# A change to a kernel

A Trainium2 kernel in raw Bass. Each change is traced through the code before it is run; then its result is given, and at the end why.

## The inputs

From the reference program:

~~~python
kernel_name = 'mk_decoder_postln_d1_seqx_r8_b4dd00'
~~~

The reference program's inputs, by name, type and shape:

~~~text
x: float32 [4, 256, 256]
ctx_1024: float32 [4, 256, 128]
L0_attn_wq: float32 [2048, 256]
L0_attn_wk: float32 [2048, 256]
L0_attn_wv: float32 [2048, 256]
L0_attn_wo: float32 [256, 2048]
L0_attn_q_norm_w: float32 [128]
L0_attn_k_norm_w: float32 [128]
L0_attn_rope_cos: float32 [256, 64]
L0_attn_rope_sin: float32 [256, 64]
L0_xattn_in_proj_w: float32 [256, 128]
L0_xattn_conv_w: float32 [256, 4]
L0_xattn_conv_b: float32 [256]
L0_xattn_x_proj_w: float32 [40, 256]
L0_xattn_dt_proj_w: float32 [256, 8]
L0_xattn_dt_proj_b: float32 [256]
L0_xattn_A_log: float32 [256, 16]
L0_xattn_D: float32 [256]
L0_ffn_gate_kernel: float32 [256, 8]
L0_ffn_wi_0: float32 [8, 256, 256]
L0_ffn_wi_1: float32 [8, 256, 256]
L0_ffn_wo: float32 [8, 256, 256]
~~~

## The kernel

This version passes the check below. Parts that the changes do not touch are left out, as marked.

~~~python
from contextlib import ExitStack
import numpy as np
import concourse.bass as bass
from concourse import mybir
ALU = mybir.AluOpType
ACT = mybir.ActivationFunctionType
F32 = mybir.dt.float32
F32R = mybir.dt.float32r
I32 = mybir.dt.int32
ds = bass.ds
P = 128
B, T, D = 4, 256, 256
N = B * T
NT = T // P
KD = D // P
HEADS, DH = 16, 128
G = 4
GROUPS = HEADS // G
GW = G * DH
DM, DI, DS, DC, DR = 128, 256, 16, 4, 8
NC = DI // P
E, M = 8, 256
KM = M // P
CAP = 50.0
RMS_EPS, LN_EPS = 1e-6, 1e-5
CAP_SCALE = DH ** -0.5 / CAP
MAGIC = float(0x5F3759DF)
HI, LO = 0, 1
K, Q, V = 0, 1, 2
FILLS = [(K, 0), (Q, 0), (K, 1), (Q, 1), (V, 0), (V, 1)]
NF = len(FILLS)
K_TURN, O_TURN, Q_TURN, Y_TURN, TURNS, EVACS, FIRST = 0, 2, 4, 6, 7, 6, 4
NEWTON = 3
CHAIN = 3 + 3 * NEWTON
def build(nc, xT, x, wkqv, woT, qw, kw, cosT, sinT, ctxT, in_projT, channels, x_projT,
          dt_projT, gate, experts, out):
    with ExitStack() as ctx:
        def sb(name, shape, dt=F32):
            return ctx.enter_context(nc.sbuf_tensor(name, shape, dt))
        def sem(name):
            return ctx.enter_context(nc.semaphore(name))
        bank = [ctx.enter_context(nc.psum_tensor(f"bank{i}", [P, 512], F32)) for i in range(8)]
        proj, turn, score = bank[0:2], bank[2:4], bank[4:6]
        pv_bank, bc_bank = bank[6], bank[7]
        ident = sb("ident", [P, P])
# ... lines 46 to 51 left out
        xhl = sb("xhl", [P, 2, KD, N], F32R)
# ... lines 53 to 66 left out
        rz = sb("rz", [P, 2, NT])
        o_s = sb("o_s", [P, NT, GW])
        oT = sb("oT", [P, G, T])
        y_acc = sb("y_acc", [P, B, NT, D])
        xn = sb("xn", [P, B, NT, D])
# ... lines 72 to 80 left out
        delta = sb("delta", [P, NC, N])
        du = sb("du", [P, NC, N])
        y_m = sb("y_m", [P, NC, N])
# ... lines 84 to 88 left out
        gate_s = sb("gate_s", [P, KD, E])
        bn = sb("bn", [P, B * NT, 6])
        mv = sb("mv", [P, B * NT, 2])
        ln_r = sb("ln_r", [P, B * NT])
        lx = sb("lx", [P, B * NT])
        lt = sb("lt", [P, B * NT])
        gl = sb("gl", [P, B * NT, E])
        rank = sb("rank", [P, E])
        g1 = sb("g1", [P, B * NT, E])
        g2 = sb("g2", [P, B * NT, E])
        oh1 = sb("oh1", [P, B * NT, E])
        cwt = sb("cwt", [P, B * NT, E])
        m1 = sb("m1", [P, B * NT])
        m2 = sb("m2", [P, B * NT])
        mr = sb("mr", [P, B * NT])
        w1 = sb("w1", [P, B * NT])
        w2 = sb("w2", [P, B * NT])
# ... lines 106 to 109 left out
        one_p = xn[:, :, :, :].rearrange("p b t d -> p (b t d)").rearrange("p (c n) -> p c n", c=NC)
        wq_raw = wraw[:, :].rearrange("p (x k n) -> p x k n", x=3, k=KD)
        wq_hl = whl[:, :, :].rearrange("p h (x k n) -> p h x k n", x=3, k=KD)
# ... lines 113 to 120 stand in the diff
        s_zeroed, s_inw, s_chan, s_small, s_x, s_tab, s_wo = (sem(n) for n in (
            "zeroed", "in_proj_loaded", "channels_loaded", "small_loaded", "x_loaded", "tables_loaded", "wo_loaded"))
        s_ctx = [sem(f"ctx_loaded{half}") for half in range(2)]
        s_wraw = [sem(f"raw_loaded{x}") for x in range(3)]
        s_xn = sem("xn_loaded")
        s_eraw = [sem(f"expert_loaded{p}") for p in range(2)]
# ... lines 127 to 134 left out
        s_whi, s_split = sem("w_high"), [sem(f"w_split{x}") for x in range(3)]
        s_proj, s_copied, s_squared, s_stat, s_scaled = (sem(n) for n in (
            "projected", "proj_copied", "squared", "norm_step", "q_scaled"))
        s_turned, s_evac, s_yadd, s_scores, s_tanh, s_exp, s_masked = (sem(n) for n in (
            "turned", "turn_copied", "y_added", "scored", "tanh_done", "exp_done", "masked"))
        s_pv, s_rz, s_onorm = sem("pv_done"), sem("z_inverted"), sem("o_normed")
# ... lines 141 to 152 stand in the diff
        @block.sync
        def _(sp):
            sp.dma_start(in_w[:, :], in_projT).then_inc(s_inw, 16)
            for half in range(2):
                at = slice(half * 512, (half + 1) * 512)
                sp.dma_start(ctx_s[:, at], ctxT[:, at]).then_inc(s_ctx[half], 16)
# ... lines 159 to 170 left out
            with sp.Fori(0, GROUPS - 1) as i:
                for x_ in range(3):
                    sp.wait_ge(s_split[x_], i + 1)
                    src = wkqv[ds(i + 1, 1), x_].rearrange("o (k p) n -> p (o k) n", p=P)
# ... lines 175 to 179 left out
            for e in range(2):
                sp.dma_start(wf_raw[:, e].rearrange("p m k n -> p (m k) n"),
                             experts[e].rearrange("(a p) n -> p a n", p=P)).then_inc(s_eraw[e], 16)
            with sp.Fori(0, E // 2 - 1) as i:
                for p in range(2):
# ... lines 185 to 195 stand in the diff
                for n, (s, m) in enumerate(pairs):
                    pe.matmul(dst, s[HI], m[HI], start=n == 0, stop=False)
                    pe.matmul(dst, s[HI], m[LO], start=False, stop=False)
                    last = pe.matmul(dst, s[LO], m[HI], start=False, stop=n == len(pairs) - 1)
                return last
# ... lines 201 to 285 left out
            def project_out(i, n):
                for t in range(NT):
                    for h in range(G):
                        w = wo_s[:, ds(i * G + h, 1), :].rearrange("p o n -> p (o n)")
# ... lines 290 to 296 stand in the diff
                evacs = U * EVACS + FIRST
                def ahead(f):
                    if f >= 2 and after:
                        fill(U + 1, (u + 1) % B, f, first if f == 4 else None)
                    if f < 2 and after2:
                        if f == 0 and u == 0:
# ... lines 303 to 309 stand in the diff
                values(U, u, 0)
# ... lines 311 to 316 left out
                if after:
                    pe.wait_ge(s_evac, evacs)
                    turn_k(U + 1, 0, n0 + K_TURN)
                    pe.wait_ge(s_yadd, U + 1)
                    turn_k(U + 1, 1, n0 + K_TURN + 1)
                ahead(5)
# ... lines 323 to 328 stand in the diff
                    pe.wait_ge(s_evac, evacs + (K_TURN + 2))
                    turn_o(U, 1, n0 + O_TURN + 1)
                else:
                    turn_o(U, 0, n0)
                    pe.wait_ge(s_yadd, U + 1)
                    turn_o(U, 1, n0 + 1)
                ahead(1)
                if after:
                    for t in range(NT):
# ... lines 338 to 347 stand in the diff
            pe.wait_ge(s_const, 1)
# ... lines 349 to 357 left out
            with pe.Fori(0, GROUPS - 1) as i:
# ... lines 359 to 410 stand in the diff
                    if not (last_pair and q == 3):
                        nq = (q + 1) % 4
# ... lines 413 to 419 stand in the diff
        def _(act):
            def copy_proj(U, par, f):
                part, t = FILLS[f]
                act.wait_ge(s_proj, U * NF + (f + 1))
# ... lines 424 to 508 left out
            def softcap(U, u, h):
                act.wait_ge(s_scores, U * 4 + (h + 1))
                act.activation(pT[:, h, 0:T], score[h % 2][:, 0:T], ACT.Tanh, scale=rs[:, u % 2, 0, h:h + 1])
                act.activation(pT[:, h, T:T + P], score[h % 2][:, T:T + P], ACT.Tanh,
                               scale=rs[:, u % 2, 2, h:h + 1]).then_inc(s_tanh, 1)
# ... lines 514 to 516 left out
            def decay(U, u, j):
                if u == 2 and j == 0:
                    act.wait_ge(s_delta, 2)
                act.wait_ge(s_scan, U * 4 + (j + 1))
                for c in range(NC):
# ... lines 522 to 528 stand in the diff
                    if f >= 2 and after:
                        copy_proj(U + 1, (u + 1) % 2, f)
                    if f < 2 and after2:
                        copy_proj(U + 2, u % 2, f)
                softcap(U, u, 0)
                exps(U, 0)
                softcap(U, u, 1)
                exps(U, 1)
                ahead(2)
                softcap(U, u, 2)
                exps(U, 2)
                ahead(3)
                decay(U, u, 1)
                softcap(U, u, 3)
                exps(U, 3)
                ahead(4)
                if after:
                    if u == B - 1:
                        act.wait_ge(s_fcur, i + 2)
                    copy_k(0, n0 + K_TURN, count + K_TURN)
                    copy_k(1, n0 + K_TURN + 1, count + (K_TURN + 1))
# ... lines 550 to 555 stand in the diff
                    copy_turned(oT, t, n0 + k, count + k)
                if after:
                    for t in range(NT):
                        copy_turned(qT, t, n0 + Q_TURN + t, count + (Q_TURN + t))
                ahead(1)
                if after:
# ... lines 562 to 567 stand in the diff
            copy_proj(1, 1, 0)
# ... lines 569 to 574 left out
            with act.Fori(0, GROUPS - 1) as i:
# ... lines 576 to 591 stand in the diff
            def high(S, par, m):
                act.wait_ge(s_h, S * 2 + (m + 1))
                act.activation(h_hl[par][:, HI, m, :], h32[:, par, m, :], ACT.Copy).then_inc(s_hhi, 1)
            def step(S, par):
                silu(S, 0)
# ... lines 597 to 609 stand in the diff
                for tap in range(1, DC):
                    for c in range(NC):
                        n = 2 * half + c
                        src = bank[2 + n][:, :].rearrange("p (b t) -> p b t", b=2)[:, :, 0:T - tap]
                        acc = y_m[:, c, half * 512:(half + 1) * 512].rearrange("p (b t) -> p b t", b=2)[:, :, tap:T]
# ... lines 615 to 644 left out
            def chain_steps(x, y, t, first, final, s, at):
                steps = [first]
                steps.append(lambda: dve.tensor_scalar(t.bitcast(I32), x.bitcast(I32), 1, None, ALU.logical_shift_right))
                steps.append(lambda: dve.tensor_scalar(y.bitcast(I32), t.bitcast(I32), -1.0, MAGIC, ALU.mult, ALU.add))
                for k in range(NEWTON):
                    dst = final if k == NEWTON - 1 else y
                    steps.append(lambda: dve.tensor_tensor(t, y, y, ALU.mult))
                    steps.append(lambda: dve.scalar_tensor_tensor(out=t, in0=t, scalar=-0.5, in1=x, op0=ALU.mult, op1=ALU.mult))
                    steps.append(lambda dst=dst: dve.scalar_tensor_tensor(out=dst, in0=t, scalar=1.5, in1=y, op0=ALU.add, op1=ALU.mult))
                for n, make in enumerate(steps):
                    if n:
                        dve.wait_ge(s, at + n)
                    make().then_inc(s, 1)
                    yield
            def norm_factors(U, par):
                c2 = CAP_SCALE ** 2
                def first():
                    dve.wait_ge(s_squared, U * 4 + 4)
                    dve.tensor_scalar(nx[:, 1::2, :], ss[:, 1::2, :], 1.0 / DH, RMS_EPS, ALU.mult, ALU.add)
                    return dve.tensor_scalar(nx[:, 0::2, :], ss[:, 0::2, :], 1.0 / (DH * c2), RMS_EPS / c2, ALU.mult, ALU.add)
                return chain_steps(nx[:, :, :], ny[:, :, :], nt[:, :, :], first, rs[:, par], s_stat, U * CHAIN)
            def run(steps, n=CHAIN):
                for _ in range(n):
                    next(steps, None)
# ... lines 669 to 727 left out
            def invert_z(U, h):
                dve.wait_ge(s_pv, U * 4 + (h + 1))
                z = pv_bank[:, :].rearrange("p (t c) -> p t c", t=NT)[:, :, DH:DH + 1]
                dve.reciprocal(rz[:, h % 2, :].rearrange("p (t o) -> p t o", o=1), z).then_inc(s_rz, 1)
            def norm_o(U, h):
                dve.wait_ge(s_rz, U * 4 + (h + 1))
# ... lines 734 to 740 stand in the diff
                    if f >= 2 and after:
                        squares_of(U + 1, f)
                    if f < 2 and after2:
                        squares_of(U + 2, f)
                def weights(part, at):
                    if splits and u == B - 2:
                        dve.wait_ge(s_copied, (U + 1) * NF + at)
                        if part == Q:
# ... lines 749 to 780 stand in the diff
                scan_in(U, u, 2)
                run(nf)
# ... lines 783 to 787 left out
                if splits and u == B - 1:
                    group_columns(i + 1)
# ... lines 790 to 795 stand in the diff
                                  turn[n_y % 2][:, :], ALU.add).then_inc(s_yadd, 1)
            dve.wait_ge(s_fac, 3)
            dve.tensor_scalar(f_cur[:, :], f_s[:, 0:G], 1.0, None, ALU.mult).then_inc(s_fcur, 1)
# ... lines 799 to 827 left out
            dve.wait_ge(s_du[0], 1)
# ... lines 829 to 939 stand in the diff
                dve.tensor_tensor(h32[:, par, m, :], sg[:, m, :], bank[2 * m + 1][:, :], ALU.mult).then_inc(s_h, 1)
            def low(S, par, m):
# ... lines 942 to 983 stand in the diff
            pool.memset(ident[:, :], 0.0)
# ... lines 985 to 1026 left out
            at = slice(512, N)
            pool.wait_ge(s_drop, 2)
            pool.tensor_tensor(du[:, :, at], du[:, :, at], one_p[:, :, at], ALU.subtract).then_inc(s_log1p[1], 1)
# ... lines 1030 to 1042 stand in the diff
                if more:
# ... lines 1044 to 1049 stand in the diff
            with pool.Fori(0, GROUPS - 1) as i:
# ... lines 1051 to 1057 stand in the diff
    a = {k.replace("L0_", ""): np.asarray(v) for k, v in inputs.items()}
# ... lines 1059 to 1093 left out
~~~

## The check

Each version is built for the chip and then run in the instruction-level simulator with its race detector on. The run must end, and the outputs must be finite and agree with the reference within bounds. A version can fail by a data race, a semaphore race, a deadlock, NaN or inf, wrong values, a read of memory that it has not written, or a refusal by the build. The simulator fills memory that was never written with NaN and refuses most reads of bytes that still belong to an earlier tile. The race detector takes semaphore waits and drains, with what follows from them, as order. Queue order serves between TensorE's matmuls and transposes, except in the row-tile case below; on another engine it does not order a compute instruction's write after an earlier compute instruction's read, whatever the distance. It also counts as data races, when nothing orders them, two engines on one PSUM bank and 32-partition quadrant, reads included; two matmuls from different row tiles of one tiling mode into one bank and quadrant; and two Pool instructions in which different Q7 cores both read or both write the same 16 partitions, the cores being counted from each operand's start partition. A wait on an engine's compute instruction covers its earlier compute instructions. Most reads of SBUF or PSUM bytes last written under another tensor's name are refused, padding included.

## Change 1, to the kernel above

~~~diff
--- before.py
+++ after.py
@@ -113,8 +113,8 @@
         wf_raw = wraw[:, :].rearrange("p (s m k n) -> p s m k n", s=2, m=3, k=KD)
         wf_hl = whl[:, :, :].rearrange("p h (s m k n) -> p h s m k n", s=2, m=3, k=KD)
         x2T = u_s
-        tanh_s = delta[:, :, :].rearrange("p c n -> p (c n)").rearrange("p (b t d) -> p b t d", b=B, t=NT)
-        gated = du[:, :, :].rearrange("p c n -> p (c n)").rearrange("p (b c l) -> p b c l", b=B, c=NC)
+        gate_in = delta
+        gated = du
         sg = dA[:, :, :, :].rearrange("p s c t -> p s (c t)")
         h_hl = [xd_hl[:, :, :].rearrange("p h (m n) -> p h m n", m=KM), h_odd[:, :, :, :]]
         h32 = qk[:, :, :].rearrange("p (r m) n -> p r m n", r=2)
@@ -141,12 +141,15 @@
         s_fcur, s_ystart = sem("score_factors"), sem("y_started")
         s_cur, s_bc, s_bcfree, s_dA, s_dbu, s_scan, s_ysum = (sem(n) for n in (
             "group_columns", "bc_spread", "bc_used", "dA_ready", "dbu_ready", "scanned", "y_summed"))
-        s_mid, s_tg, s_gt, s_x2, s_x2T, s_x2c, s_logit, s_ge = (sem(n) for n in (
-            "mid_step", "tanh_gate", "gated_turned", "x2_ready", "x2_turned", "x2_copied", "logits", "gate_exp"))
+        s_radd, s_mid, s_gate, s_gt, s_tg, s_x2, s_x2T, s_x2c, s_logit = (sem(n) for n in (
+            "x_added", "x1_ready", "gate_ready", "gated", "gated_turned", "x2_ready", "x2_turned", "x2_copied", "logits"))
+        s_a, s_b, s_c = ([sem(f"{n}{b}") for b in range(B)] for n in ("norm1_step", "norm2_step", "norm3_step"))
+        s_gd, s_ge, s_rank = sem("logit_gap"), sem("gap_exp"), sem("rank_made")
+        s_route = [sem(f"router_step{half}") for half in range(2)]
         s_x2hi, s_x2hl, s_ehi, s_esplit = sem("x2_high"), sem("x2_split"), sem("expert_high"), sem("expert_split")
         s_h0, s_h1, s_sg, s_h, s_hhi, s_hlo, s_out, s_outfree = (sem(n) for n in (
             "h0_done", "h1_done", "silu_done", "h_ready", "h_high", "h_low", "out_done", "out_added"))
-        s_store, s_fin, s_own = sem("stored"), sem("normed"), sem("dve_step")
+        s_store, s_fin = sem("stored"), sem("normed")
         block = ctx.enter_context(nc.Block())
         def bcast(ap, shape):
             return ap.broadcast_to(shape)
@@ -185,11 +188,10 @@
                     sp.wait_ge(s_esplit, i * 2 + (p + 1))
                     src = experts[ds(i * 2 + (2 + p), 1)].rearrange("o (a p) n -> p (o a) n", p=P)
                     sp.dma_start(wf_raw[:, p].rearrange("p m k n -> p (m k) n"), src).then_inc(s_eraw[p], 16)
-            for half in range(2):
-                sp.wait_ge(s_fin, half + 1)
-                sp.dma_start(out.rearrange("(b t p) d -> p b t d", p=P, t=NT)[:, 2 * half:2 * half + 2],
-                             xn[:, 2 * half:2 * half + 2]).then_inc(s_store, 16)
-            sp.wait_ge(s_store, 32)
+            for b in range(B):
+                sp.wait_ge(s_fin, b + 1)
+                sp.dma_start(out.rearrange("(b t p) d -> p b t d", p=P, t=NT)[:, b], xn[:, b]).then_inc(s_store, 16)
+            sp.wait_ge(s_store, 16 * B)
         @block.tensor
         def _(pe):
             def three_pass(dst, pairs):
@@ -290,7 +292,51 @@
                         last = pe.matmul(turn[n % 2][:, t * D:(t + 1) * D], oT[:, h, t * P:(t + 1) * P], w,
                                          start=h == 0, stop=h == G - 1)
                 last.then_inc(s_turned, 1)
-            def unit(i, u, after, after2):
+            gate_bank, x2_bank = [score[0], score[0], score[0], pv_bank], [score[1], proj[1], bc_bank, bc_bank]
+            logit_bank = [score[1], pv_bank]
+            def turn_gated(b):
+                pe.wait_ge(s_gt, b + 1)
+                for l in range(NT):
+                    for c in range(NC):
+                        last = pe.transpose(gate_bank[b][:, l * DI + c * P:l * DI + (c + 1) * P],
+                                            gated[:, c, b * T + l * P:b * T + (l + 1) * P], ident[:, :])
+                last.then_inc(s_tg, 1)
+            def turn_x2(b):
+                pe.wait_ge(s_x2, b + 1)
+                for k in range(KD):
+                    for t in range(NT):
+                        last = pe.transpose(x2_bank[b][:, k * T + t * P:k * T + (t + 1) * P],
+                                            xn[:, b, t, k * P:(k + 1) * P], ident[:, :])
+                last.then_inc(s_x2T, 1)
+            def logits(half):
+                pe.wait_ge(s_x2c, 2 * half + 2)
+                for n in range(4 * half, 4 * half + 4):
+                    for k in range(KD):
+                        last = pe.matmul(logit_bank[half][:, n * E:(n + 1) * E], x2T[:, k, n * P:(n + 1) * P],
+                                         gate_s[:, k, :], start=k == 0, stop=k == KD - 1)
+                last.then_inc(s_logit, 1)
+            def hidden(S, e, slot, half, ms=range(KM)):
+                if half == 0:
+                    pe.wait_ge(s_esplit, e + 1)
+                for m in ms:
+                    if not (isinstance(S, int) and S == 0):
+                        pe.wait_ge(s_h, S * 2 + (m - 1))
+                    for w, s_done in ((0, s_h0), (1, s_h1)):
+                        pairs = [((wf_hl[:, HI, slot, w, k, m * P:(m + 1) * P], wf_hl[:, LO, slot, w, k, m * P:(m + 1) * P]),
+                                  (xhl[:, HI, k, half * 512:(half + 1) * 512], xhl[:, LO, k, half * 512:(half + 1) * 512]))
+                                 for k in range(KD)]
+                        three_pass(bank[2 * m + w][:, :], pairs).then_inc(s_done, 1)
+            def down(S, slot, par):
+                pe.wait_ge(s_hlo, S * 2 + 2)
+                for r in range(2):
+                    pe.wait_ge(s_outfree, S * 2 + (r + 1))
+                    for t in range(2):
+                        at = (2 * r + t) * P
+                        pairs = [((h_hl[par][:, HI, m, at:at + P], h_hl[par][:, LO, m, at:at + P]),
+                                  (wf_hl[:, HI, slot, 2, m, :], wf_hl[:, LO, slot, 2, m, :])) for m in range(KM)]
+                        last = three_pass(bank[4 + r][:, t * D:(t + 1) * D], pairs)
+                    last.then_inc(s_out, 1)
+            def unit(i, u, after, after2, ending=False):
                 U = i * B + u
                 first, second = (i + 1 if u == B - 1 else None), (i + 1 if u == B - 2 else None)
                 n0 = TURNS * u
@@ -303,7 +349,11 @@
                             pe.wait_ge(s_xsplit, 2 * KD)
                         fill(U + 2, (u + 2) % B, f, second)
                 spread(U, i, u, 0)
+                if ending and u >= 2:
+                    pe.wait_ge(s_b[u - 2], 1)
                 scores(U, 0)
+                if ending and u == 3:
+                    pe.wait_ge(s_x2hi, 1)
                 scores(U, 1)
                 ahead(2)
                 scores(U, 2)
@@ -323,6 +373,9 @@
                 values(U, u, 3)
                 spread(U, i, u, 2)
                 ahead(0)
+                if ending and u == 3:
+                    pe.wait_ge(s_copied, U * NF + NF)
+                    turn_x2(1)
                 if after:
                     pe.wait_ge(s_evac, evacs + (K_TURN + 1))
                     turn_o(U, 0, n0 + O_TURN)
@@ -338,10 +391,16 @@
                         pe.wait_ge(s_evac, evacs + (O_TURN + t + 1))
                         turn_q(U + 1, t, n0 + Q_TURN + t)
                 spread(U, i, u, 3)
+                if ending and u >= 1:
+                    pe.wait_ge(s_tanh, U * 4 + 4)
+                    if u == 2:
+                        turn_x2(0)
+                    turn_gated(u - 1)
                 if after:
                     pe.wait_ge(s_evac, evacs + (Q_TURN + 1))
                     project_out(i, n0 + Y_TURN)
                 else:
+                    logits(0)
                     pe.wait_ge(s_evac, evacs + 2)
                     project_out(i, n0 + 2)
             pe.wait_ge(s_z, 1)
@@ -359,52 +418,26 @@
                 for u in range(B):
                     unit(i, u, True, True)
             for u in range(B):
-                unit(GROUPS - 1, u, u < B - 1, u < B - 2)
-            for b in range(B):
-                pe.wait_ge(s_gt, b + 1)
-                for l in range(NT):
-                    for c in range(NC):
-                        last = pe.transpose(bank[b % 4][:, l * DI + c * P:l * DI + (c + 1) * P],
-                                            gated[:, b, c, l * P:(l + 1) * P], ident[:, :])
-                last.then_inc(s_tg, 1)
-            for b in range(B):
-                pe.wait_ge(s_x2, b + 1)
-                for k in range(KD):
-                    for t in range(NT):
-                        last = pe.transpose(bank[b % 4][:, k * T + t * P:k * T + (t + 1) * P],
-                                            xn[:, b, t, k * P:(k + 1) * P], ident[:, :])
-                last.then_inc(s_x2T, 1)
-            for b in range(B):
-                pe.wait_ge(s_x2c, b + 1)
-                for t in range(NT):
-                    at = b * T + t * P
-                    for k in range(KD):
-                        last = pe.matmul(bank[7][:, (b * NT + t) * E:(b * NT + t + 1) * E], x2T[:, k, at:at + P],
-                                         gate_s[:, k, :], start=k == 0, stop=k == KD - 1)
-            last.then_inc(s_logit, 1)
-            def hidden(S, e, slot, half):
-                if half == 0:
-                    pe.wait_ge(s_esplit, e + 1)
-                for m in range(KM):
-                    if not (isinstance(S, int) and S == 0):
-                        pe.wait_ge(s_h, S * 2 + (m - 1))
-                    for w, s_done in ((0, s_h0), (1, s_h1)):
-                        pairs = [((wf_hl[:, HI, slot, w, k, m * P:(m + 1) * P], wf_hl[:, LO, slot, w, k, m * P:(m + 1) * P]),
-                                  (xhl[:, HI, k, half * 512:(half + 1) * 512], xhl[:, LO, k, half * 512:(half + 1) * 512]))
-                                 for k in range(KD)]
-                        three_pass(bank[2 * m + w][:, :], pairs).then_inc(s_done, 1)
-            def down(S, slot, par):
-                pe.wait_ge(s_hlo, S * 2 + 2)
-                for r in range(2):
-                    pe.wait_ge(s_outfree, S * 2 + (r + 1))
-                    for t in range(2):
-                        at = (2 * r + t) * P
-                        pairs = [((h_hl[par][:, HI, m, at:at + P], h_hl[par][:, LO, m, at:at + P]),
-                                  (wf_hl[:, HI, slot, 2, m, :], wf_hl[:, LO, slot, 2, m, :])) for m in range(KM)]
-                        last = three_pass(bank[4 + r][:, t * D:(t + 1) * D], pairs)
-                    last.then_inc(s_out, 1)
+                unit(GROUPS - 1, u, u < B - 1, u < B - 2, True)
+            pe.wait_ge(s_x2hl, 2)
+            hidden(0, 0, 0, 0, [0])
+            pe.wait_ge(s_yadd, GROUPS * B + 1)
+            hidden(0, 0, 0, 0, [1])
+            pe.wait_ge(s_bcfree, GROUPS * B * 4 + 1)
+            hidden(1, 1, 1, 0)
+            turn_x2(2)
+            turn_gated(3)
+            down(0, 0, 0)
+            down(1, 1, 1)
+            pe.wait_ge(s_x2hi, 3)
+            turn_x2(3)
+            logits(1)
             pe.wait_ge(s_x2hl, B)
-            hidden(0, 0, 0, 0)
+            hidden(2, 0, 0, 1)
+            down(2, 0, 0)
+            hidden(3, 1, 1, 1)
+            hidden(4, 2, 0, 0)
+            down(3, 1, 1)
             def experts_pair(i, last_pair):
                 for q in range(4):
                     S = i * 4 + q
@@ -413,7 +446,7 @@
                         e = i * 2 + ((q + 1) // 2)
                         hidden(S + 1, e, nq // 2, nq % 2)
                     down(S, q // 2, q % 2)
-            with pe.Fori(0, E // 2 - 1) as i:
+            with pe.Fori(1, E // 2 - 1) as i:
                 experts_pair(i, False)
             experts_pair(E // 2 - 1, True)
         @block.scalar
@@ -522,7 +555,21 @@
                     last = act.activation(dA[:, j % 2, c, :], delta[:, c, u * T:(u + 1) * T], ACT.Exp,
                                           scale=a_cur[:, c, j:j + 1])
                 last.then_inc(s_dA, 1)
-            def unit(i, u, after, after2):
+            x2_bank = [score[1], proj[1], bc_bank, bc_bank]
+            def gate(b):
+                act.wait_ge(s_mid, b + 1)
+                act.activation(gate_in[:, :, b * T:(b + 1) * T], y_acc[:, b], ACT.Silu).then_inc(s_gate, 1)
+            def copy_x2(b):
+                at = slice(b * T, (b + 1) * T)
+                src = x2_bank[b][:, :].rearrange("p (k t) -> p k t", k=KD)
+                act.wait_ge(s_x2T, b + 1)
+                act.activation(x2T[:, :, at], src, ACT.Copy).then_inc(s_x2c, 1)
+                act.activation(xhl[:, HI, :, at], src, ACT.Copy).then_inc(s_x2hi, 1)
+            def gap_exp(half):
+                n = slice(4 * half, 4 * half + 4)
+                act.wait_ge(s_gd, half + 1)
+                act.activation(w1[:, n], m2[:, n], ACT.Exp).then_inc(s_ge, 1)
+            def unit(i, u, after, after2, ending=False):
                 U = i * B + u
                 n0, count = TURNS * u, U * TURNS + FIRST
                 def ahead(f):
@@ -550,6 +597,10 @@
                 decay(U, u, 2)
                 ahead(5)
                 decay(U, u, 3)
+                if ending and u >= 1:
+                    gate(u - 1)
+                if ending and u == 3:
+                    copy_x2(1)
                 ahead(0)
                 for t in range(NT):
                     k = (O_TURN if after else 0) + t
@@ -562,6 +613,8 @@
                     if u == B - 1:
                         act.wait_ge(s_cur, i + 2)
                     decay(U + 1, (u + 1) % B, 0)
+                if ending and u == 2:
+                    copy_x2(0)
             act.wait_ge(s_fcur, 1)
             for t in range(NT):
                 copy_k(t, t, t)
@@ -576,16 +629,7 @@
                 for u in range(B):
                     unit(i, u, True, True)
             for u in range(B):
-                unit(GROUPS - 1, u, u < B - 1, u < B - 2)
-            for b in range(B):
-                act.wait_ge(s_mid, b + 1)
-                act.activation(tanh_s[:, b], y_acc[:, b], ACT.Tanh, scale=0.5).then_inc(s_tanh, 1)
-            for b in range(B):
-                act.wait_ge(s_x2T, b + 1)
-                act.activation(x2T[:, :, b * T:(b + 1) * T], bank[b % 4][:, :].rearrange("p (k t) -> p k t", k=KD),
-                               ACT.Copy).then_inc(s_x2c, 1)
-            act.wait_ge(s_ge, 1)
-            act.activation(w1[:, :], m2[:, :], ACT.Exp).then_inc(s_ge, 1)
+                unit(GROUPS - 1, u, u < B - 1, u < B - 2, True)
             def silu(S, m):
                 act.wait_ge(s_h0, S * 2 + (m + 1))
                 act.activation(sg[:, m, :], bank[2 * m][:, :], ACT.Silu).then_inc(s_sg, 1)
@@ -597,13 +641,32 @@
                 silu(S, 1)
                 high(S, par, 0)
                 high(S, par, 1)
-            with act.Fori(0, E // 2) as i:
+            gap_exp(0)
+            act.wait_ge(s_scan, GROUPS * B * 4 + 2)
+            silu(0, 0)
+            silu(0, 1)
+            high(0, 0, 0)
+            high(0, 0, 1)
+            gate(3)
+            silu(1, 0)
+            silu(1, 1)
+            copy_x2(2)
+            high(1, 1, 0)
+            high(1, 1, 1)
+            copy_x2(3)
+            gap_exp(1)
+            step(2, 0)
+            step(3, 1)
+            with act.Fori(1, E // 2) as i:
                 for q in range(4):
                     step(i * 4 + q, q % 2)
         @block.vector
         def _(dve):
             dve.memset(xp_w[:, :, :], 0.0)
             dve.memset(dt_w[:, :], 0.0).then_inc(s_zeroed, 1)
+            for e in range(E):
+                last = dve.memset(rank[:, e:e + 1], float(E - e))
+            last.then_inc(s_rank, 1)
             dve.memset(rz[:, :, :], 0.0).then_inc(s_scan, 2)
             dve.wait_ge(s_chan, 16)
             for half in range(2):
@@ -734,7 +797,102 @@
                 o = pv_bank[:, :].rearrange("p (t c) -> p t c", t=NT)[:, :, 0:DH]
                 dve.tensor_tensor(o_s[:, :, h * DH:(h + 1) * DH], o,
                                   bcast(rz[:, h % 2, :].rearrange("p (t o) -> p t o", o=1), [P, NT, DH]), ALU.mult).then_inc(s_onorm, 1)
-            def unit(i, u, after, after2, splits):
+            def layer_norm(buf, b, s_step, at, s_done):
+                n = slice(NT * b, NT * (b + 1))
+                if at:
+                    dve.wait_ge(s_step, at)
+                for t in range(NT):
+                    last = dve.bn_stats(bn[:, NT * b + t, :], buf[:, b, t, :])
+                last.then_inc(s_step, 1)
+                yield
+                dve.wait_ge(s_step, at + 1)
+                for t in range(NT):
+                    last = dve.bn_aggr(mv[:, NT * b + t, :], bn[:, NT * b + t, :])
+                last.then_inc(s_step, 1)
+                yield
+                def first():
+                    dve.wait_ge(s_step, at + 2)
+                    return dve.tensor_scalar(lx[:, n], mv[:, n, 1], LN_EPS, None, ALU.add)
+                yield from chain_steps(lx[:, n], ln_r[:, n], lt[:, n], first, ln_r[:, n], s_step, at + 2)
+                dve.wait_ge(s_step, at + 2 + CHAIN)
+                for t in range(NT):
+                    m = NT * b + t
+                    last = dve.tensor_scalar(buf[:, b, t, :], buf[:, b, t, :], mv[:, m, 0:1], ln_r[:, m:m + 1],
+                                             ALU.subtract, ALU.mult)
+                last.then_inc(s_done, 1)
+                yield
+            def make_x1(b):
+                dve.wait_ge(s_radd, b + 1)
+                yield from layer_norm(y_acc, b, s_a[b], 0, s_mid)
+            def make_x2(b):
+                src = (pv_bank if b == 3 else score[0])[:, :].rearrange("p (t d) -> p t d", t=NT)
+                dve.wait_ge(s_tg, b + 1)
+                dve.tensor_tensor(xn[:, b], y_acc[:, b], src, ALU.add).then_inc(s_b[b], 1)
+                yield
+                yield from layer_norm(xn, b, s_b[b], 1, s_x2)
+            AX = mybir.AxisListType.X
+            def router(half):
+                n, NTL, done = slice(4 * half, 4 * half + 4), 4, s_route[half]
+                a, o1, r1, r2, c = gl[:, n, :], oh1[:, n, :], g1[:, n, :], g2[:, n, :], cwt[:, n, :]
+                b1, b2, br, v1, v2 = m1[:, n], m2[:, n], mr[:, n], w1[:, n], w2[:, n]
+                src = (pv_bank if half else score[1])[:, 4 * half * E:(4 * half + 4) * E]
+                rank_w = bcast(rank[:, :].rearrange("p (o e) -> p o e", o=1), [P, NTL, E])
+                def wide(col):
+                    return bcast(col.rearrange("p (n o) -> p n o", o=1), [P, NTL, E])
+                dve.wait_ge(s_rank, 1)
+                dve.wait_ge(s_logit, half + 1)
+                steps = [
+                    lambda: dve.tensor_copy(a, src.rearrange("p (n e) -> p n e", e=E)),
+                    lambda: dve.tensor_reduce(b1, a, AX, ALU.max),
+                    lambda: dve.tensor_tensor(r1, a, wide(b1), ALU.is_equal),
+                    lambda: dve.tensor_tensor(r1, r1, rank_w, ALU.mult),
+                    lambda: dve.tensor_reduce(br, r1, AX, ALU.max),
+                    lambda: dve.tensor_tensor(o1, r1, wide(br), ALU.is_equal),
+                    lambda: dve.scalar_tensor_tensor(out=a, in0=o1, scalar=-3.0e38, in1=a, op0=ALU.mult, op1=ALU.add),
+                    lambda: dve.tensor_reduce(b2, a, AX, ALU.max),
+                    lambda: dve.tensor_tensor(r2, a, wide(b2), ALU.is_equal),
+                ]
+                for k, make in enumerate(steps):
+                    if k:
+                        dve.wait_ge(done, k)
+                    make().then_inc(done, 1)
+                    yield
+                at = len(steps)
+                dve.wait_ge(done, at)
+                dve.tensor_tensor(b2, b2, b1, ALU.subtract).then_inc(s_gd, 1)
+                dve.tensor_tensor(r2, r2, rank_w, ALU.mult).then_inc(done, 1)
+                yield
+                dve.wait_ge(done, at + 1)
+                dve.tensor_reduce(br, r2, AX, ALU.max).then_inc(done, 1)
+                yield
+                dve.wait_ge(done, at + 2)
+                dve.tensor_tensor(r2, r2, wide(br), ALU.is_equal).then_inc(done, 1)
+                yield
+                dve.wait_ge(s_ge, half + 1)
+                dve.tensor_scalar(v2, v1, 1.0, None, ALU.add).then_inc(done, 1)
+                yield
+                dve.wait_ge(done, at + 4)
+                dve.reciprocal(v2, v2).then_inc(done, 1)
+                yield
+                dve.wait_ge(done, at + 5)
+                dve.tensor_tensor(v1, v1, v2, ALU.mult).then_inc(done, 1)
+                dve.tensor_tensor(o1, o1, wide(v2), ALU.mult).then_inc(done, 1)
+                yield
+                dve.wait_ge(done, at + 6)
+                dve.tensor_tensor(r2, r2, wide(v1), ALU.mult).then_inc(done, 1)
+                yield
+                dve.wait_ge(done, at + 8)
+                dve.tensor_tensor(c, o1, r2, ALU.add).then_inc(done, 1)
+                yield
+            ROUTED = 18
+            def expert_high(p, times):
+                dve.wait_ge(s_eraw[p], times * 16)
+                dve.tensor_copy(wf_hl[:, HI, p], wf_raw[:, p]).then_inc(s_ehi, 1)
+            def mix(*streams):
+                streams = list(streams)
+                while streams:
+                    streams = [g for g in streams if next(g, g) is not g]
+            def unit(i, u, after, after2, splits, early=(), late=()):
                 U = i * B + u
                 nf = norm_factors(U + 1, (u + 1) % 2) if after else iter(())
                 def ahead(f):
@@ -749,32 +907,49 @@
                             split(i + 1, part)
                         else:
                             split_high(i + 1, part)
+                def beside(streams, n=1):
+                    for g in streams:
+                        run(g, n)
                 scan_in(U, u, 0)
+                beside(early)
                 scan(U, 0)
+                beside(early)
                 if splits and u == B - 1:
                     dve.wait_ge(s_evac, U * EVACS + FIRST)
                     dve.tensor_scalar(f_cur[:, :], f_s[:, ds(i * G + G, G)], 1.0, None, ALU.mult).then_inc(s_fcur, 1)
                 scan_out(U, 0)
+                beside(early)
                 invert_z(U, 0)
                 ahead(2)
+                beside(early)
                 norm_o(U, 0)
+                beside(early)
                 weights(K, 3)
                 ahead(3)
                 invert_z(U, 1)
                 run(nf, 1)
+                beside(early)
                 norm_o(U, 1)
                 run(nf, 1)
+                beside(early)
                 scan_in(U, u, 1)
                 run(nf, 1)
+                beside(early)
                 scan(U, 1)
                 run(nf, 1)
+                beside(early)
                 invert_z(U, 2)
                 run(nf, 1)
+                beside(early)
                 norm_o(U, 2)
+                beside(early)
                 scan_out(U, 1)
-                run(nf, 5)
+                for _ in range(5):
+                    run(nf, 1)
+                    beside(early)
                 invert_z(U, 3)
                 run(nf, 1)
+                beside(early)
                 norm_o(U, 3)
                 weights(Q, 4)
                 run(nf, 1)
@@ -790,6 +965,11 @@
                 scan_out(U, 3)
                 weights(V, 6)
                 ahead(1)
+                if not after2 and u == B - 2:
+                    dve.wait_ge(s_copied, (U + 1) * NF + NF)
+                    expert_high(0, 1)
+                    expert_high(1, 1)
+                beside(late, 3)
                 n_y = TURNS * u + (Y_TURN if after else 2)
                 dve.wait_ge(s_turned, U * TURNS + (FIRST + (Y_TURN if after else 2) + 1))
                 dve.tensor_tensor(y_acc[:, u].rearrange("p t d -> p (t d)"), y_acc[:, u].rearrange("p t d -> p (t d)"),
@@ -829,111 +1009,11 @@
             with dve.Fori(0, GROUPS - 1) as i:
                 for u in range(B):
                     unit(i, u, True, True, True)
+            x1, x2 = [make_x1(b) for b in range(B)], [make_x2(b) for b in range(B)]
             for u in range(B):
-                unit(GROUPS - 1, u, u < B - 1, u < B - 2, False)
-            own = [0]
-            def mark(ins):
-                own[0] += 1
-                ins.then_inc(s_own, 1)
-            def seen():
-                dve.wait_ge(s_own, own[0])
-            def inverse_std(lo, hi):
-                n = slice(lo, hi)
-                at = own[0]
-                steps = chain_steps(lx[:, n], ln_r[:, n], lt[:, n],
-                                    lambda: dve.tensor_scalar(lx[:, n], mv[:, n, 1], LN_EPS, None, ALU.add),
-                                    ln_r[:, n], s_own, at)
-                run(steps)
-                own[0] += CHAIN
-            def layer_norm(buf, tiles):
-                for n in tiles:
-                    last = dve.bn_stats(bn[:, n, :], buf[:, n // NT, n % NT, :])
-                mark(last)
-                seen()
-                for n in tiles:
-                    last = dve.bn_aggr(mv[:, n, :], bn[:, n, :])
-                mark(last)
-                seen()
-                inverse_std(tiles[0], tiles[-1] + 1)
-                seen()
-            def normalise(buf, n):
-                t = buf[:, n // NT, n % NT, :]
-                return dve.tensor_scalar(t, t, mv[:, n, 0:1], ln_r[:, n:n + 1], ALU.subtract, ALU.mult)
-            tiles = list(range(B * NT))
-            dve.wait_ge(s_xn, 16)
-            dve.wait_ge(s_yadd, GROUPS * B + 1)
-            for b in range(B):
-                last = dve.tensor_tensor(y_acc[:, b], y_acc[:, b], xn[:, b], ALU.add)
-            mark(last)
-            seen()
-            layer_norm(y_acc, tiles)
-            for b in range(B):
-                normalise(y_acc, 2 * b)
-                normalise(y_acc, 2 * b + 1).then_inc(s_mid, 1)
-            dve.wait_ge(s_ysum, GROUPS * B * 4 + 2)
-            for b in range(B):
-                dve.wait_ge(s_tanh, GROUPS * B * 4 + b + 1)
-                mark(dve.scalar_tensor_tensor(out=tanh_s[:, b], in0=tanh_s[:, b], scalar=1.0, in1=y_acc[:, b],
-                                              op0=ALU.add, op1=ALU.mult))
-                seen()
-                dve.scalar_tensor_tensor(out=gated[:, b], in0=y_m[:, :, b * T:(b + 1) * T], scalar=0.5, in1=tanh_s[:, b],
-                                         op0=ALU.mult, op1=ALU.mult).then_inc(s_gt, 1)
-            for b in range(B):
-                dve.wait_ge(s_tg, b + 1)
-                last = dve.tensor_tensor(xn[:, b], y_acc[:, b], bank[b % 4][:, :].rearrange("p (t d) -> p t d", t=NT), ALU.add)
-            mark(last)
-            seen()
-            layer_norm(xn, tiles)
-            for b in range(B):
-                normalise(xn, 2 * b)
-                normalise(xn, 2 * b + 1).then_inc(s_x2, 1)
-            for b in range(B):
-                at = slice(b * T, (b + 1) * T)
-                dve.wait_ge(s_x2c, b + 1)
-                dve.tensor_copy(xhl[:, HI, :, at], x2T[:, :, at]).then_inc(s_x2hi, 1)
-                dve.wait_ge(s_x2hi, b + 1)
-                dve.tensor_tensor(xhl[:, LO, :, at], x2T[:, :, at], xhl[:, HI, :, at].bitcast(F32), ALU.subtract).then_inc(s_x2hl, 1)
-            def split_expert(e_plus, p, times):
-                dve.wait_ge(s_eraw[p], times * 16)
-                dve.tensor_copy(wf_hl[:, HI, p], wf_raw[:, p]).then_inc(s_ehi, 1)
-                dve.wait_ge(s_ehi, e_plus)
-                dve.tensor_tensor(wf_hl[:, LO, p], wf_raw[:, p], wf_hl[:, HI, p].bitcast(F32), ALU.subtract).then_inc(s_esplit, 1)
-            split_expert(1, 0, 1)
-            split_expert(2, 1, 1)
-            for e in range(E):
-                last = dve.memset(rank[:, e:e + 1], float(E - e))
-            mark(last)
-            dve.wait_ge(s_logit, 1)
-            NTL = B * NT
-            def wide(col):
-                return bcast(col[:, :].rearrange("p (n o) -> p n o", o=1), [P, NTL, E])
-            rank_w = bcast(rank[:, :].rearrange("p (o e) -> p o e", o=1), [P, NTL, E])
-            AX = mybir.AxisListType.X
-            def do(ins):
-                mark(ins)
-                seen()
-            do(dve.tensor_copy(gl[:, :, :], bank[7][:, 0:NTL * E].rearrange("p (n e) -> p n e", e=E)))
-            do(dve.tensor_reduce(m1[:, :], gl[:, :, :], AX, ALU.max))
-            do(dve.tensor_tensor(g1[:, :, :], gl[:, :, :], wide(m1), ALU.is_equal))
-            do(dve.tensor_tensor(g1[:, :, :], g1[:, :, :], rank_w, ALU.mult))
-            do(dve.tensor_reduce(mr[:, :], g1[:, :, :], AX, ALU.max))
-            do(dve.tensor_tensor(oh1[:, :, :], g1[:, :, :], wide(mr), ALU.is_equal))
-            do(dve.scalar_tensor_tensor(out=gl[:, :, :], in0=oh1[:, :, :], scalar=-3.0e38, in1=gl[:, :, :], op0=ALU.mult, op1=ALU.add))
-            do(dve.tensor_reduce(m2[:, :], gl[:, :, :], AX, ALU.max))
-            do(dve.tensor_tensor(g2[:, :, :], gl[:, :, :], wide(m2), ALU.is_equal))
-            dve.tensor_tensor(m2[:, :], m2[:, :], m1[:, :], ALU.subtract).then_inc(s_ge, 1)
-            do(dve.tensor_tensor(g2[:, :, :], g2[:, :, :], rank_w, ALU.mult))
-            do(dve.tensor_reduce(mr[:, :], g2[:, :, :], AX, ALU.max))
-            do(dve.tensor_tensor(g2[:, :, :], g2[:, :, :], wide(mr), ALU.is_equal))
-            dve.wait_ge(s_ge, 2)
-            do(dve.tensor_scalar(w2[:, :], w1[:, :], 1.0, None, ALU.add))
-            do(dve.reciprocal(w2[:, :], w2[:, :]))
-            do(dve.tensor_tensor(w1[:, :], w1[:, :], w2[:, :], ALU.mult))
-            do(dve.tensor_tensor(g2[:, :, :], g2[:, :, :], wide(w1), ALU.mult))
-            do(dve.tensor_tensor(oh1[:, :, :], oh1[:, :, :], wide(w2), ALU.mult))
-            mark(dve.tensor_tensor(cwt[:, :, :], oh1[:, :, :], g2[:, :, :], ALU.add))
-            seen()
-            dve.memset(lt[:, 0:1], 0.0).then_inc(s_outfree, 2)
+                unit(GROUPS - 1, u, u < B - 1, u < B - 2, False,
+                     early=([x2[u - 2]] if u >= 2 else []) + ([x1[u - 1]] if u >= 1 else []),
+                     late=[x2[u - 1]] if u >= 1 else [])
             def make_h(S, par, m):
                 dve.wait_ge(s_sg, S * 2 + (m + 1))
                 dve.wait_ge(s_h1, S * 2 + (m + 1))
@@ -942,42 +1022,78 @@
                 dve.wait_ge(s_hhi, S * 2 + (m + 1))
                 dve.tensor_tensor(h_hl[par][:, LO, m, :], h32[:, par, m, :], h_hl[par][:, HI, m, :].bitcast(F32),
                                   ALU.subtract).then_inc(s_hlo, 1)
+            def add_row(S, half, e, r):
+                dve.wait_ge(s_out, S * 2 + (r + 1))
+                for t in range(2):
+                    n = half * 4 + 2 * r + t
+                    acc = xn[:, n // NT, n % NT, :]
+                    w = cwt[:, n, ds(e, 1)]
+                    last = dve.scalar_tensor_tensor(out=acc, in0=bank[4 + r][:, t * D:(t + 1) * D], scalar=w, in1=acc,
+                                                    op0=ALU.mult, op1=ALU.add)
+                last.then_inc(s_outfree, 1)
             def add_out(S, half, e):
                 for r in range(2):
-                    dve.wait_ge(s_out, S * 2 + (r + 1))
-                    for t in range(2):
-                        n = half * 4 + 2 * r + t
-                        acc = xn[:, n // NT, n % NT, :]
-                        w = cwt[:, n, ds(e, 1)]
-                        last = dve.scalar_tensor_tensor(out=acc, in0=bank[4 + r][:, t * D:(t + 1) * D], scalar=w, in1=acc,
-                                                        op0=ALU.mult, op1=ALU.add)
-                    last.then_inc(s_outfree, 1)
+                    add_row(S, half, e, r)
             def make(S, par):
                 make_h(S, par, 0)
                 make_h(S, par, 1)
                 low(S, par, 0)
                 low(S, par, 1)
-            make(0, 0)
+            def make_steps(S, par):
+                for m in range(KM):
+                    make_h(S, par, m)
+                    yield
+                for m in range(KM):
+                    low(S, par, m)
+                    yield
+            def add_steps(S, half, e):
+                for r in range(2):
+                    add_row(S, half, e, r)
+                    yield
+            r0, r1 = router(0), router(1)
+            for _ in range(5):
+                run(x2[2], 1)
+                run(r0, 1)
+            for _ in range(8):
+                for g in (x1[3], x2[2], r0):
+                    run(g, 1)
+            mix(x1[3], x2[2], r0, make_steps(0, 0))
+            dve.wait_ge(s_route[0], ROUTED)
+            dve.memset(rz[:, :, :], 0.0).then_inc(s_outfree, 2)
+            m1_, a0 = make_steps(1, 1), add_steps(0, 0, 0)
+            run(m1_, 2)
+            run(x2[3], 1)
+            mix(x2[3], m1_, a0)
+            add_out(1, 0, 1)
+            mix(r1)
+            dve.wait_ge(s_route[1], ROUTED)
+            make(2, 0)
+            add_out(2, 1, 0)
+            expert_high(0, 2)
+            make(3, 1)
+            make(4, 0)
+            add_out(3, 1, 1)
+            expert_high(1, 2)
             def experts_pair(i, last_pair):
                 for q in range(4):
                     S = i * 4 + q
                     if not (last_pair and q == 3):
                         make(S + 1, (q + 1) % 2)
-                    add_out(S, q % 2, i * 2 + q // 2)
+                        add_out(S, q % 2, i * 2 + q // 2)
                     if q % 2 == 1 and not last_pair:
-                        p = q // 2
-                        split_expert(i * 2 + (3 + p), p, i + 2)
-            with dve.Fori(0, E // 2 - 1) as i:
+                        expert_high(q // 2, i + 2)
+            with dve.Fori(1, E // 2 - 1) as i:
                 experts_pair(i, False)
             experts_pair(E // 2 - 1, True)
-            for half in range(2):
-                t4 = tiles[4 * half:4 * half + 4]
-                if half == 0:
-                    dve.wait_ge(s_outfree, 2 * 2 * E + 2)
-                layer_norm(xn, t4)
-                for n in t4:
-                    last = normalise(xn, n)
-                last.then_inc(s_fin, 1)
+            def last_out(r):
+                add_row(2 * E - 1, 1, E - 1, r)
+                yield
+                yield from layer_norm(xn, 2 + r, s_c[2 + r], 0, s_fin)
+            x3 = [layer_norm(xn, b, s_c[b], 0, s_fin) for b in range(2)]
+            for _ in range(3):
+                run(x3[0], 1)
+                run(x3[1], 1)
+            mix(*x3, last_out(0), last_out(1))
         @block.gpsimd
         def _(pool):
             pool.memset(y_acc[:, :, :, :], 0.0).then_inc(s_yadd, 1)
@@ -1030,13 +1146,35 @@
             pool.memset(pool_mark[:, :], 0.0).then_inc(s_ysum, 2)
             pool.wait_ge(s_delta, 2)
             pool.tensor_tensor(du[:, :, at], delta[:, :, at], u_s[:, :, at], ALU.mult).then_inc(s_du[1], 1)
-            def unit(i, u, more, splits):
+            def add_x(b):
+                pool.wait_ge(s_xn, 16)
+                pool.wait_ge(s_yadd, (GROUPS - 1) * B + b + 2)
+                pool.tensor_tensor(y_acc[:, b], y_acc[:, b], xn[:, b], ALU.add).then_inc(s_radd, 1)
+            def gate_y(b):
+                at = slice(b * T, (b + 1) * T)
+                pool.wait_ge(s_gate, b + 1)
+                pool.wait_ge(s_ysum, ((GROUPS - 1) * B + b) * 4 + 6)
+                pool.tensor_tensor(gated[:, :, at], y_m[:, :, at], gate_in[:, :, at], ALU.mult).then_inc(s_gt, 1)
+            def low_x2(b):
+                at = slice(b * T, (b + 1) * T)
+                pool.wait_ge(s_x2hi, b + 1)
+                pool.wait_ge(s_x2c, b + 1)
+                pool.tensor_tensor(xhl[:, LO, :, at], x2T[:, :, at], xhl[:, HI, :, at].bitcast(F32), ALU.subtract).then_inc(s_x2hl, 1)
+            def low_expert(e, p):
+                pool.wait_ge(s_ehi, e + 1)
+                pool.tensor_tensor(wf_hl[:, LO, p], wf_raw[:, p], wf_hl[:, HI, p].bitcast(F32), ALU.subtract).then_inc(s_esplit, 1)
+            def unit(i, u, more, splits, ending=False):
                 U = i * B + u
+                if ending and u >= 1:
+                    add_x(u - 1)
                 mask(U, 0)
                 mask(U, 1)
                 sum_y(U, u, 0)
                 mask(U, 2)
                 mask(U, 3)
+                if ending and u == 3:
+                    low_x2(0)
+                    low_expert(0, 0)
                 if splits and u == B - 2:
                     split_low(i + 1, K)
                 sum_y(U, u, 1)
@@ -1044,6 +1182,8 @@
                     scale_q(U + 1, (u + 1) % 2, 0)
                     scale_q(U + 1, (u + 1) % 2, 1)
                 sum_y(U, u, 2)
+                if ending and u >= 1:
+                    gate_y(u - 1)
                 sum_y(U, u, 3)
                 if splits and u == B - 2:
                     split_low(i + 1, V)
@@ -1051,7 +1191,16 @@
                 for u in range(B):
                     unit(i, u, True, True)
             for u in range(B):
-                unit(GROUPS - 1, u, u < B - 1, False)
+                unit(GROUPS - 1, u, u < B - 1, False, True)
+            low_x2(1)
+            add_x(3)
+            low_expert(1, 1)
+            gate_y(3)
+            low_x2(2)
+            low_x2(3)
+            with pool.Fori(1, E // 2) as i:
+                for p in range(2):
+                    low_expert(i * 2 + p, p)
 def kernel(**inputs):
     import concourse.bacc as _bacc
     from concourse.bass_utils import run_bass_kernel_spmd as _run
~~~

### Trace

1. Hunks in order.
- Aliases: `gate_in = delta`, `gated = du`, replacing reshaped views.
- Semaphores: `s_radd`, `s_gate`, per-batch `s_a`, `s_b`, `s_c`, `s_gd`, `s_rank`, `s_route`; `s_own` is dropped.
- SP: four stores on `s_fin`, one per b.
- PE: `turn_gated`, `turn_x2` and `logits` move into the last group's units and in among the first expert steps, on score, proj[1], bc_bank and pv_bank; the first expert steps are reordered, and the loop starts at i=1.
- ACT: `gate` (Silu), `copy_x2`, `gap_exp`, and a matching prologue.
- DVE: generator `layer_norm`, `make_x1`, `make_x2`, `router`, `expert_high`; a new tail with `last_out` and `x3`.
- Pool: `add_x`, `gate_y`, `low_x2`, `low_expert`.

2. Does `add_x` see finished rows? It waits `s_yadd >= 12 + b + 2`. The Pool memset gives 1 and each unit one more, so b=0 needs 14, which is unit 12. For b=3 it needs 17, after unit 15. `make_x1` waits `s_radd >= b + 1`. Closed.

3. Do the early and late streams finish on time? `make_x2` has 1+1+1+12+1 = 16 steps and `make_x1` 15. `beside(early)` is called 17 times per unit and `beside(late, 3)` gives three steps. `x2[0]` takes 3 in unit 1 and finishes at the 13th early call of unit 2, before PE's `turn_x2(0)` needs it. In unit 3 `x2[1]` finishes likewise, at a call that needs only work PE issued before `turn_x2(1)`. There is no cycle.

4. Does Silu overwrite `delta` while `decay` still reads it on the same engine? `gate(b)` waits `s_mid`, which follows `s_radd`, then unit b's `s_yadd` on DVE, after that unit's scans, which waited for the decays. Ordered by the chain. `gated` over `du` columns b waits `s_ysum >= (12+b)*4+6`, unit b's last sum given the 2 added initially.

5. Are the PSUM banks shared safely?
- score[0]: `turn_gated(u-1)` follows `s_tanh >= U*4+4`; the next `scores(U, 0)` waits `s_b[u-2] >= 1`, the DVE add that reads it.
- score[1]: `turn_x2(0)` is followed by `s_x2hi >= 1` before `scores(U, 1)` of unit 3.
- bank 1: `hidden(0)` waits `s_x2hl >= 2`, which follows `copy_x2(1)`.
- turn banks: m=1 waits `s_yadd >= 17`.
- bank 7: `turn_x2(2)` follows `s_bcfree >= 65`. Whether that count starts at 1 is decided in lines left out. `turn_x2(3)` waits `s_x2hi >= 3`.
- pv_bank: `turn_gated(3)` reaches back through `s_gt`, `s_gate`, `s_mid` to DVE after `norm_o`. `logits(1)` waits `s_x2c >= 4`, after the x2[3] add.

6. Do the router counts fit? Nine steps give 9; then r2*rank gives 10, the reduction 11, is_equal 12, w2 13, the reciprocal 14, v1 15, o1 16, r2 17 and c 18. The waits `at + 4` = 13, `at + 5` = 14, `at + 6` = 15 and `at + 8` = 17 match, and `ROUTED = 18`. `s_gd` reaches 1 then 2, matching `gap_exp`.

7. Does the prologue deadlock? ACT's `gap_exp(0)` needs router step 10, reached in the 5+8 rounds; step 13 then waits `s_ge`. `gate(3)` needs `x1[3]`, finished in the first `mix`. PE `hidden(1)` needs `s_h` 1 and 2 and `s_esplit >= 2`; Pool makes `low_expert(1, 1)` before `gate_y(3)`. `down(0)` needs `s_outfree` 1 and 2, from the memset with +2. `down(1)` needs 3 and 4, from `a0`. `hidden(4)` needs `s_esplit >= 3`, from `expert_high(0, 2)`, issued before `make(3, 1)`. No cycle is found.

8. Expert buffers: `expert_high(0, 2)` follows `add_out(2, 1, 0)`, so PE's `down(2)` has read slot 0. In the loop i=1, q=1 calls `expert_high(0, 3)` after `add_out(5)`; i=2 ends at times 4, or 64 on `s_eraw`. Eight experts in all, agreeing with SP's loads.

9. Consecutive accumulations into xn: S=0 and S=1 are now both half 0. `add_row(1, ., ., r)` waits `s_out >= 3 + r`; PE's `down(1)` waited `s_outfree >= 3 + r`, which only `add_row(0, r)` can supply beyond the memset's 2. This read after write is ordered through PE.

10. Is the final norm's read of xn ordered the same way? The removed code had `dve.wait_ge(s_outfree, 2 * 2 * E + 2)`, i.e. 34, before the last `layer_norm`. The new one is `layer_norm(xn, b, s_c[b], 0, s_fin)`; with `at` = 0, `if at:` skips the only wait before `bn_stats`. In the last pair (i=3), q=2 runs `make(15, 1)` and `add_out(14, 0, 7)`, which writes xn[:, 0] and xn[:, 1]; q=3 does nothing on DVE. Then `run(x3[0], 1)` issues `bn_stats` on `buf[:, 0, t, :]`.

11. Could another wait cover it? After `add_row(14, r=0)` raises `s_outfree` to 31, the only DVE wait is `s_out >= 30` for r=1. PE's `down(14)` row 1 waited `s_outfree >= 30`, met before the row 0 add. `down(15)` row 0 waits for 31, but DVE waits on `s_out >= 31` only later, inside `last_out(0)`. So nothing orders row 0's write before b=0's statistics. For b=1, `add_row(14, r=1)` writes xn[:, 1], and only the first x3[0] statistic comes between, with no wait at all.

12. The same holds in `last_out`. `add_row(15, 1, 7, r)` writes xn[:, 2 + r] and raises `s_outfree` to 33 or 34, which nobody waits for. In the next mix round x3[0] and x3[1] wait for their own fourth steps, issued before those adds. Then `bn_stats` reads xn[:, 2 + r].

13. Does Vector queue order suffice? On page "VectorE: DVE Perf Modes", the Trainium skill says the pipeline flush is not a data-visibility fence: a same-engine read after write was measured stale at a tile's tail, and a semaphore or an intervening op removes it. In b=1's case the writes and reads are only a few instructions apart. The detector takes only waits and drains as order here, and neither is present.

14. Weighing: the bank handovers and semaphore counts close, except the `s_bcfree` start that is not printed. The missing wait before the four final `bn_stats` is met on every schedule. The forecast is a data race on `xn` between `add_row` and `bn_stats` on DVE.

Verdict before the run: it fails with a data race (chance of passing: 7 in 100).

### Result

The version failed with a data race.

~~~text
RaceCondition: Single-core race (core 0)
READ(xn) without proper synchronization with prior op WRITE(xn) which is DVE instruction #1511, but this READ is only synchronized with DVE instructions through #1508.
Prior Instruction I-5059 : DVE TensorScalarPtr wait:S[out_done]>=29 out=[dt.float32@xn_set:[[2048, 128], [1, 256]]] in=[dt.float32@bank4_set:[[512, 128], [1, 256]], dt.float32@cwt_set+7:[[64, 128], [1, 1]], dt.float32@xn_set:[[2048, 128], [1, 256]]] op0=AluOpType.mult reverse0=False op1=AluOpType.add reverse1=False apply_transpose=False is_tensor_scalar_addr=False is_scalar_tensor_tensor=True is_tensor_tensor_scan=False negate_second_output=False 
Current Instruction I-5064 : DVE BNStats out=[dt.float32@bn_set:[[48, 128], [1, 6]]] in=[dt.float32@xn_set:[[2048, 128], [1, 256]]] 
~~~

## Trying a fix

Steps 10 to 12 found this. `S[out_done]>=29` with `bank4` is `add_row(14, 0, 7, 0)`, whose `xn` write is DVE #1511; the `BNStats` is `x3[0]`'s first, ordered only through #1508. Both `x3` streams and both `last_out` streams need completion waits on `s_outfree`.

~~~diff
--- before.py
+++ after.py
@@ -1089,6 +1089,8 @@
                 add_row(2 * E - 1, 1, E - 1, r)
                 yield
+                dve.wait_ge(s_outfree, 2 * 2 * E + 1 + r)
                 yield from layer_norm(xn, 2 + r, s_c[2 + r], 0, s_fin)
             x3 = [layer_norm(xn, b, s_c[b], 0, s_fin) for b in range(2)]
+            dve.wait_ge(s_outfree, 2 * 2 * E)
             for _ in range(3):
                 run(x3[0], 1)
~~~

The initial 2 and thirty row adds through S=14 give 32, so that wait covers `xn[:, 0]` and `xn[:, 1]`. S=15 raises the count to 33 and 34, matching `last_out(0)` and `last_out(1)`. Every counted increment is issued earlier on DVE, so no deadlock follows. Increment 34 may be outstanding at the wait for 33, but one engine raises both. A later fault in the stores or values could still have been hidden; that risk is small. Chance of passing: 88 in 100.

The patched version passed the check.

The run confirms that the patched version passes the simulator's check; it was not run on a chip. The patch cures the fault with real completion waits and keeps the split tail. It orders slightly more than is needed: `x3[0]` needs only 31 for `xn[:, 0]` but waits for 32, so for row 1 too. The wait in `last_out` was not tested alone, so its need rests on the code.

## Why change 1 failed

The deciding rule is the check's own: on Vector, only waits and drains give order. The removed tail had `dve.wait_ge(s_outfree, 2 * 2 * E + 2)`, 34, before the `layer_norm` calls of the final pass; that protected their reads of `xn` in the passing kernel.

For a chip this is unclear. The VectorE page says that one intervening Vector op removed the measured staleness, and the printed order puts three other writes between the named pair.

The trace in hindsight. The forecast was right. Step 10 decided it, and step 11 followed the counts 31 and 30 to the missing order. Step 11 is false in "only the first x3[0] statistic comes between": one generator step issues two `bn_stats`, t = 0 and 1. Step 14 miscounts in the same way: its "four final `bn_stats`" are four generator steps, which issue eight instructions. The finding stands. Step 12's second place, `bn_stats` after the adds of S = 15, is not named in the message; the patched version closes it with the waits for 33 and 34. Step 5 left the start of `s_bcfree` open on left-out lines; the patched version keeps those lines and passes, which settles that doubt for the simulator only.

To carry over. When a single tail pass is split into generators on one Vector queue, check that each generator's first read still has a wait or a drain covering the last write of its buffer, above all where a step count of 0 skips the wait.
